# A change to a kernel

A Trainium2 kernel in Tile for eight cores. Each change is traced through the code before it is run; then its result is given, and at the end why.

## The inputs

From the reference program:

~~~python
kernel_name = 'mk_conv_preact_d1_conv_nchw256_294fd3'
_drawn_inputs = setup_float32
def setup_float32(seed: int = 0):
    np.random.seed(seed)
    _w = jnp.asarray
    def _rec_inputs():
        import jax
        import jax.numpy as jnp
        _gk = jax.random.key(0)
        x = -0.000125 + 0.9999 * jax.random.normal(jax.random.fold_in(_gk, 1), (32, 256, 64, 64), jnp.float32)
        return x
    x = _rec_inputs()
    def _L0_conv_setup():
        import jax, jax.numpy as jnp
        import numpy as np
        K = 3
        key = jax.random.key(0)
        k1, k2 = jax.random.split(key)
        B, CIN, COUT, L = (32, 256, 256, 64)
        x = jax.random.normal(k1, (B, CIN, L, L), dtype=jnp.float32)
        rng = jnp.sqrt(jnp.asarray(1.0 / (CIN * K * K), dtype=jnp.float32))
        weight = (jax.random.uniform(k2, (COUT, CIN, K, K), dtype=jnp.float32) - 0.5) * 2.0 * rng
        return {'x': x, 'weight': weight}
    _L0_conv_all = _L0_conv_setup()
    _L0_conv_in = {k: v for k, v in _L0_conv_all.items() if k in ('weight', )}
    del _L0_conv_all
    return {
        "x": x,
        "L0_conv_weight": _L0_conv_in["weight"],
    }
def setup_float32(seed=0):
    import zlib
    import numpy as np
    out = dict(_drawn_inputs(seed))
    spreads = {}
    factors = {}
    for name, (base, spread) in spreads.items():
        noise = np.random.default_rng([zlib.crc32(name.encode()), seed]).standard_normal(out[name].shape)
        drawn = base * np.exp(spread * noise) if base else spread * noise
        out[name] = jnp.asarray(drawn.astype(out[name].dtype))
    for name, factor in factors.items():
        out[name] = (out[name] * factor).astype(out[name].dtype)
    return out
def setup_inputs():
    return {k: jnp.asarray(v).astype(jnp.bfloat16) for k, v in setup_float32(0).items()}
~~~

## The kernel

This version passes the check below.

~~~python
import concourse.bass as bass
from concourse import mybir
from concourse.libnrt import ArmIdentity, fabric_of
ET = mybir.EngineType
POOL, SP = ET.Pool, ET.SP
AF = mybir.ActivationFunctionType
OP = mybir.AluOpType
BF = mybir.dt.bfloat16
FH = mybir.dt.float16
F32 = mybir.dt.float32
N = 128
ARMS = [ArmIdentity(k, n=N) for k in range(N)]
PA = {a.logical: a.pa for a in ARMS}
W66 = 66
VP = 2 + 8 * W66 + 2
TORDER = [1, 2, 3, 4, 0, 5]
PLANE = {1: 0, 3: 1, 2: 2, 4: 3, 0: 4, 5: 5}
ESCALE = {0: 1.0, 1: -1.0 / 6, 2: -1.0 / 6, 3: 1.0 / 6, 4: 1.0 / 6, 5: 1.0}
TPOS = {1: 0, 2: 1, 3: 2, 4: 3, 0: 4, 5: 5}
NIMG = 4
SL = 2
UNITS = [(0, j // 8, j, 4) for j in (0, 4, 8, 12)]
for _i in range(1, NIMG):
    UNITS += [(_i, 0, 0, 8), (_i, 1, 8, 8)]
BG = {
    0: {5: ["n010"]}, 1: {2: ["n011"], 5: ["q100"]}, 2: {2: ["q101"], 5: ["q110"]}, 3: {2: ["s1-0"], 5: ["q111"]},
    4: {0: ["s1-1"]}, 5: {0: ["r1--"], 1: ["n100"], 4: ["n101"]}, 6: {2: ["n110"], 5: ["q200"]},
    7: {2: ["n111"], 5: ["q201"]}, 8: {0: ["q210"], 2: ["q211"], 4: ["s2-0", "s2-1"]},
    9: {0: ["r2--"], 1: ["n200"], 3: ["n201"], 5: ["q300"]}, 10: {0: ["n210"], 2: ["n211"], 4: ["q301"]},
    11: {1: ["q310"], 3: ["q311"]}, 12: {1: ["s3-0"], 3: ["s3-1"]},
    13: {0: ["r3--"], 1: ["n300"], 3: ["n301"]}, 14: {1: ["n310"], 3: ["n311"]},
}
def input_shard_spec():
    return {"x": (("core_a", "core_b", "hbm"), None, None, None)}
def kernel(tc, ins, outs):
    nc = tc.nc
    x, w, out = ins["x"], ins["L0_conv_weight"], outs[0]
    fab = fabric_of("TRN2")
    act, dve, gps, pe = nc.scalar, nc.vector, nc.gpsimd, nc.tensor
    with (
        tc.sbuf_pool(name="cst", bufs=1) as cst,
        tc.sbuf_pool(name="st", bufs=2) as stp,
        tc.sbuf_pool(name="mb", bufs=2) as mbp,
        tc.sbuf_pool(name="rs", bufs=3) as rsp,
        tc.psum_pool(name="ps", bufs=8) as psp,
    ):
        recv = [[cst.tile([128, 2048], BF, name=f"recv{r}_{s}") for s in range(SL)] for r in range(7)]
        U = cst.tile([128, 2, 2, 3, 6, 128], BF, name="U")
        xs = [cst.tile([128, 2, 32, 64], BF, name=f"x{i}") for i in range(6)]
        xpad = [cst.tile([128, 2, 36, W66], FH, name=f"xpad{h}") for h in range(2)]
        V = [cst.tile([128, 2, 6, VP], FH, name=f"V{i}") for i in range(2)]
        junk = cst.tile([128, 2048], BF, name="junk")
        tmp = cst.tile([128, 64 * W66], FH, name="tmp")
        Gm = cst.tile([128, 128], F32, name="Gm")
        Gb = cst.tile([128, 128], BF, name="Gb")
        eye = cst.tile([128, 128], BF, name="eye")
        ek = [V[1][:, 0, i, 2:514].bitcast(BF) for i in range(3)]
        e4 = V[1][:, 0, 3, 2:130].bitcast(BF)
        one = cst.tile([128, 1], F32, name="one")
        xr = {(i, h): xs[(2 * i + h) % 6] for i in range(NIMG) for h in range(2)}
        wraw = []
        def load_w(cob):
            t = mbp.tile([128, 6, 512], BF, name="Mb")[:].rearrange("p a b -> p (a b)")[:, 0:2304]
            nc.sync.dma_start(t, w[cob * 128:(cob + 1) * 128].rearrange("o i a b -> o (i a b)"))
            wraw.append(t.rearrange("p (i k) -> p i k", k=9))
        def load(img, h):
            for cb in range(2):
                nc.sync.dma_start(xr[img, h][:, cb], x[img, cb * 128:(cb + 1) * 128, h * 32:(h + 1) * 32, :])
        def body(cc):
            rs = [[cc.sems[r * SL + s] for s in range(SL)] for r in range(7)]
            cs = [cc.sems[7 * SL + s] for s in range(SL)]
            load_w(0)
            load(0, 0)
            load(0, 1)
            load_w(1)
            for img in (1, 2):
                load(img, 0)
                load(img, 1)
            dve.memset(one[:], 1.0)
            dve.memset(junk[:, 0:512], 0.0)
            act.activation(one[:], one[:], AF.Sqrt)
            gps.memset(eye[:], 1.0)
            gps.affine_select(out=eye[:], in_=eye[:], compare_op=OP.is_equal, fill=0.0, base=0,
                              pattern=[[-1, 128]], channel_multiplier=1)
            gps.memset(Gm[:], 0.125 / 4096)
            g3 = Gm[:].rearrange("p (g e) -> p g e", e=8)
            gps.affine_select(out=g3, in_=g3, compare_op=OP.is_ge, fill=0.0, base=0,
                              pattern=[[-8, 16], [0, 8]], channel_multiplier=1)
            gps.affine_select(out=g3, in_=g3, compare_op=OP.is_ge, fill=0.0, base=7,
                              pattern=[[8, 16], [0, 8]], channel_multiplier=-1)
            for h in range(2):
                zr = 0 if h == 0 else 33
                gps.memset(xpad[h][:, :, zr, :], 0.0)
                gps.memset(xpad[h][:, :, 34:36, :], 0.0)
                gps.memset(xpad[h][:, :, :, 64:66], 0.0)
            for v in V:
                gps.memset(v[:, :, :, 0:2], 0.0)
                gps.memset(v[:, :, :, VP - 2:VP], 0.0)
            coef = [[1, 1, .25, .25], [1, -1, .5, -.5], [1, 1, 1, 1]]
            for ky in range(3):
                for t in range(4):
                    dve.tensor_scalar(ek[ky][:, t * 128:(t + 1) * 128], eye[:], float(coef[ky][t]), None, OP.mult)
            dve.tensor_scalar(e4, eye[:], 0.25, None, OP.mult)
            dve.tensor_copy(Gb[:], Gm[:])
            warm = psp.tile([128, 512], F32, name="M")
            for _ in range(9):
                pe.matmul(warm[:], lhsT=junk[:, 0:128], rhs=junk[:, 0:512], start=True, stop=True)
            def prep_u(cob, cb, kxs=range(3)):
                for kx in kxs:
                    lw = [wraw[cob][:, cb * 128:(cb + 1) * 128, ky * 3 + kx] for ky in range(3)]
                    pa = psp.tile([128, 512], F32, name="M")
                    for ky in range(3):
                        pe.matmul(pa[:], lhsT=lw[ky], rhs=ek[ky], start=(ky == 0), stop=(ky == 2))
                    pb = psp.tile([128, 512], F32, name="M")
                    pe.matmul(pb[:, 0:128], lhsT=lw[0], rhs=e4, start=True, stop=True)
                    pe.matmul(pb[:, 128:256], lhsT=lw[2], rhs=eye[:], start=True, stop=True)
                    act.activation(U[:, cb, cob, kx, 0:4, :].rearrange("p t c -> p (t c)"), pa[:], AF.Copy)
                    act.activation(U[:, cb, cob, kx, 4:6, :].rearrange("p t c -> p (t c)"), pb[:, 0:256], AF.Copy)
            stat = {}
            def new_stat(img):
                stat[img] = dict(
                    acc=stp.tile([128, 2, 3], F32, name="acc"),
                    mean=stp.tile([128, 2], F32, name="mean"),
                    pm={})
            def flat(img, h, cb):
                return xr[img, h][:, cb].rearrange("p a b -> p (a b)")
            def square(img, cb, col, src, on_dve=False):
                if img not in stat:
                    new_stat(img)
                a = stat[img]["acc"][:, cb, col:col + 1]
                o = junk[:, 0:src.shape[1]]
                if on_dve:
                    dve.scalar_tensor_tensor(tmp[:, 0:src.shape[1]].bitcast(BF), src, 1.0, src, OP.mult, OP.mult, accum_out=a)
                else:
                    act.activation(o, src, AF.Square, accum_out=a)
            def sums(img, h, cb):
                pm = stat[img]["pm"]
                if cb not in pm:
                    pm[cb] = psp.tile([128, 512], F32, name="M")
                src = flat(img, h, cb)
                for q in range(4):
                    pe.matmul(pm[cb][:], lhsT=Gb[:], rhs=src[:, q * 512:(q + 1) * 512],
                              start=(h == 0 and q == 0), stop=(h == 1 and q == 3))
            def mean(img, cb, on_dve=False):
                o = stat[img]["mean"][:, cb:cb + 1]
                if on_dve:
                    dve.tensor_reduce(out=o, in_=stat[img]["pm"][cb][:], op=OP.add, axis=mybir.AxisListType.X)
                else:
                    act.activation(junk[:, 0:512], stat[img]["pm"][cb][:], AF.Copy, accum_out=o)
            def stat_mm(img, cols):
                s = stat[img]
                s["ps"] = psp.tile([128, 512], F32, name="M")
                for cb in range(2):
                    for c in range(cols[cb]):
                        pe.matmul(s["ps"][:, cb:cb + 1], lhsT=Gm[:], rhs=s["acc"][:, cb, c:c + 1],
                                  start=(c == 0), stop=(c == cols[cb] - 1))
            def stat_var(img):
                s = stat[img]
                s["var"] = var = stp.tile([128, 2], F32, name="var")
                dve.tensor_tensor(var[:], s["mean"][:], s["mean"][:], OP.mult)
                dve.tensor_tensor(var[:], s["ps"][:, 0:2], var[:], OP.subtract)
                dve.tensor_scalar(var[:], var[:], 0.0, 1e-5, OP.max, OP.add)
            def stat_rstd(img):
                s = stat[img]
                s["rstd"] = stp.tile([128, 2], F32, name="rstd")
                s["nb"] = stp.tile([128, 2], F32, name="nb")
                act.activation(s["var"][:], s["var"][:], AF.Sqrt)
                dve.reciprocal(s["rstd"][:], s["var"][:])
                dve.scalar_tensor_tensor(s["nb"][:], s["mean"][:], -1.0, s["rstd"][:], OP.mult, OP.mult)
            def norm(img, h, cb, ra, rb, on_dve=False):
                s = stat[img]
                while ra < rb:
                    r0 = ra + 32 * h - 1
                    hh = r0 // 32
                    m = min(rb - ra, 32 * (hh + 1) - r0)
                    o = xpad[h][:, cb, ra:ra + m, 0:64]
                    i = xr[img, hh][:, cb, r0 - 32 * hh:r0 - 32 * hh + m, :]
                    if on_dve:
                        dve.tensor_scalar(o, i, s["rstd"][:, cb:cb + 1], s["nb"][:, cb:cb + 1], OP.mult, OP.add)
                    else:
                        act.activation(o, i, AF.Identity, scale=s["rstd"][:, cb:cb + 1], bias=s["nb"][:, cb:cb + 1])
                    ra += m
            def transform(u, v, c0, nb):
                img, h, j0, n = u
                R = 4 * (j0 - 8 * h)
                cs_ = slice(c0, c0 + nb)
                rows = lambda a: xpad[h][:, cs_, a:a + 4 * n, :]
                quad = lambda t: t.rearrange("p c (j k) w -> p c j k w", k=4)
                fl = lambda t: t.rearrange("p c r w -> p c (r w)")
                fk = lambda t: t.rearrange("p c j k w -> p c j (k w)")
                vo = lambda t: v[:, cs_, t, 2:2 + n * W66].rearrange("p c (j w) -> p c j w", w=W66)
                D = scratch("D", nb, n, 4)
                E = scratch("E", nb, n, 2)
                BA = scratch("BA", nb, n, 2)
                Df = D.rearrange("p c j k w -> p c (j k) w")
                dve.tensor_scalar(fk(E), fk(quad(rows(R + 1))[:, :, :, 0:2]), 4.0, None, OP.mult)
                dve.tensor_tensor(fl(Df), fl(rows(R + 2)), fl(rows(R)), OP.subtract)
                dve.tensor_tensor(fk(BA), fk(quad(rows(R + 3))[:, :, :, 0:2]), fk(E), OP.subtract)
                D2 = scratch("E", nb, n, 1)[:, :, :, 0, :]
                dve.tensor_scalar(D2, D[:, :, :, 1], 2.0, None, OP.mult)
                dve.tensor_scalar(fk(D[:, :, :, 0:2]), fk(D[:, :, :, 0:2]), 4.0, None, OP.mult)
                b, a = BA[:, :, :, 0, :], BA[:, :, :, 1, :]
                dve.tensor_tensor(vo(1), a, b, OP.add)
                dve.tensor_tensor(vo(2), a, b, OP.subtract)
                dve.tensor_tensor(vo(3), D[:, :, :, 2], D2, OP.add)
                dve.tensor_tensor(vo(4), D[:, :, :, 2], D2, OP.subtract)
                dve.tensor_tensor(vo(0), D[:, :, :, 2], D[:, :, :, 0], OP.subtract)
                dve.tensor_tensor(vo(5), D[:, :, :, 3], D[:, :, :, 1], OP.subtract)
            def scratch(name, nb, n, k):
                o = {"D": 0, "E": 32, "BA": 48}[name] * W66
                return tmp[:, o:o + nb * n * k * W66].rearrange("p (c j k w) -> p c j k w", c=nb, k=k, w=W66)
            late = []
            def background(item):
                kind, img, h, cb = item[0], int(item[1]), item[2], int(item[3].replace("-", "0"))
                if kind == "r":
                    stat_rstd(img)
                elif kind == "q":
                    square(img, cb, int(h), flat(img, int(h), cb))
                elif kind == "n":
                    norm(img, int(h), cb, 1 - int(h), 34 - int(h))
                else:
                    for hh in range(2):
                        sums(img, hh, cb)
                    mean(img, cb)
                    if cb == 1:
                        stat_mm(img, (2, 2))
                        late.append(lambda: stat_var(img))
            def group(u, cob, v, work):
                img, h, j0, n = u
                mb = mbp.tile([128, 6, 512], BF, name="Mb")
                for idx, t in enumerate(TORDER):
                    ps = psp.tile([128, 512], F32, name="M")
                    i = 0
                    o3 = ps[:, 0:n * 64].rearrange("p (j w) -> p j w", w=64)
                    if t in (0, 5):
                        r = 4 * j0 - 32 * h + (3 if t == 5 else 0)
                        pe.matmul(o3, lhsT=eye[:], rhs=xr[img, h][:, cob, r:r + 4 * n - 3:4, :], start=True, stop=False)
                        i = 1
                    for cb in range(2):
                        for kx in range(3):
                            rhs = v[:, cb, t, 1 + kx:1 + kx + n * W66].rearrange("p (j w) -> p j w", w=W66)[:, :, 0:64]
                            pe.matmul(o3,
                                      lhsT=U[:, cb, cob, kx, TPOS[t], :],
                                      rhs=rhs, start=(i == 0), stop=(cb == 1 and kx == 2))
                            i += 1
                    act.activation(mb[:, PLANE[t], 0:n * 64], ps[:, 0:n * 64], AF.Copy, scale=ESCALE[t])
                    for item in work.get(idx, ()):
                        background(item)
                return mb
            def output(u, cob, mb):
                img, h, j0, n = u
                F = n * 64
                Wt = tmp[:, 0:7 * 512].bitcast(BF).rearrange("p (k f) -> p k f", k=7)
                res = rsp.tile([128, 2048], BF, name="res")
                dve.tensor_tensor(Wt[:, 0:2, 0:F], mb[:, 0:2, 0:F], mb[:, 2:4, 0:F], OP.add)
                dve.tensor_tensor(Wt[:, 5:7, 0:F], mb[:, 0:2, 0:F], mb[:, 2:4, 0:F], OP.subtract)
                dve.tensor_scalar(Wt[:, 3, 0:F], Wt[:, 1, 0:F], 4.0, None, OP.mult)
                dve.tensor_scalar(Wt[:, 2, 0:F], Wt[:, 6, 0:F], 2.0, None, OP.mult)
                dve.tensor_scalar(Wt[:, 4, 0:F], Wt[:, 6, 0:F], 8.0, None, OP.mult)
                p = Wt[:, 0:1, 0:F].broadcast_to([128, 2, F])
                q = Wt[:, 5:6, 0:F].broadcast_to([128, 2, F])
                dve.tensor_tensor(Wt[:, 1:4:2, 0:F], Wt[:, 1:4:2, 0:F], p, OP.add)
                dve.tensor_tensor(Wt[:, 2:5:2, 0:F], Wt[:, 2:5:2, 0:F], q, OP.add)
                rv = res[:, 0:4 * F].rearrange("p (j k w) -> p k j w", k=4, w=64)
                lr = 4 * j0 - 32 * h
                xv = xr[img, h][:, cob, lr:lr + 4 * n, :].rearrange("p (j k) w -> p k j w", k=4)
                yv = Wt[:, :, 0:F].rearrange("p k (j w) -> p k j w", w=64)
                mv = mb[:, 4:6, 0:F].rearrange("p k (j w) -> p k j w", w=64)
                dve.tensor_tensor(rv[:, 0:4:3], yv[:, 1:5:3], mv, OP.add)
                dve.tensor_tensor(rv[:, 1:3], yv[:, 2:4], xv[:, 1:3], OP.add)
                return res
            stage = [0]
            def exchange(u, cob, res, last):
                img, h, j0, n = u
                k = stage[0]
                stage[0] += 1
                s = k % SL
                F = 4 * n * 64
                def dst(r):
                    return out[4 * r + img, cob * 128:(cob + 1) * 128, 4 * j0:4 * (j0 + n), :].rearrange("c a b -> c (a b)")
                for arm in tc.SwitchCoreId([POOL, SP], n=N):
                    rank = arm.logical % 8
                    me = arm.pa
                    if rank == 0:
                        nc.sync.dma_start(dst(0), res[:, 0:F])
                        for r in range(1, 8):
                            src = PA[arm.logical + r]
                            nd = fab.get_dma_mask(src.rid, int(src.se_id), me.rid, int(me.se_id)).bit_count()
                            cc.wait_inc(rs[r - 1][s], nd, acquire=[recv[r - 1][s][:]])
                            nc.sync.dma_start(dst(r), recv[r - 1][s][:, 0:F])
                            if k >= 1 and not last:
                                o = 1 - s
                                m = fab.get_dma_mask(me.rid, int(me.se_id), src.rid, int(src.se_id))
                                m &= -m
                                cc.remote_sem_update(cs[o], pid=src.pnc, routing_id=src.rid, dma_engine_mask=m,
                                                     release=[recv[r - 1][o][:]])
                    else:
                        t = PA[arm.logical - rank]
                        m = fab.get_dma_mask(me.rid, int(me.se_id), t.rid, int(t.se_id))
                        if k >= SL:
                            cc.wait_inc(cs[s], 1, block_collective=True)
                        cc.remote_dma(recv[rank - 1][s][:, 0:F], res[:, 0:F], remote_sem=rs[rank - 1][s],
                                      pid=t.pnc, routing_id=t.rid, dma_engine_mask=m)
            square(0, 0, 0, flat(0, 0, 0), on_dve=True)
            square(0, 1, 0, flat(0, 0, 1), on_dve=True)
            prep_u(0, 0)
            sums(0, 0, 0)
            sums(0, 0, 1)
            square(0, 0, 1, flat(0, 1, 0))
            sums(0, 1, 0)
            square(0, 1, 1, flat(0, 1, 1)[:, 0:1280], on_dve=True)
            square(0, 1, 2, flat(0, 1, 1)[:, 1280:2048])
            mean(0, 0, on_dve=True)
            sums(0, 1, 1)
            mean(0, 1)
            stat_mm(0, (2, 3))
            stat_var(0)
            stat_rstd(0)
            prep_u(0, 1)
            for cb in range(2):
                norm(0, 0, cb, 1, 19, on_dve=True)
            transform(UNITS[0], V[0], 0, 2)
            for cb in range(2):
                prep_u(1, cb)
            for cb in range(2):
                norm(0, 0, cb, 19, 34, on_dve=True)
            for ui, u in enumerate(UNITS):
                img, h, j0, n = u
                nxt = UNITS[ui + 1] if ui + 1 < len(UNITS) else None
                for cob in range(2):
                    k = stage[0]
                    mb = group(u, cob, V[ui % 2], BG.get(k, {}))
                    if nxt and nxt[3] == 8:
                        transform(nxt, V[(ui + 1) % 2], cob, 1)
                    elif nxt and cob == 0:
                        transform(nxt, V[(ui + 1) % 2], 0, 2)
                    while late:
                        late.pop(0)()
                    res = output(u, cob, mb)
                    if k in (3, 7):
                        load(3, k // 4)
                    exchange(u, cob, res, nxt is None and cob == 1)
        with tc.collective(
            replica_groups=[list(range(8))],
            shared_outs=[recv[r][s][:] for r in range(7) for s in range(SL)],
            sems=8 * SL,
        ) as cc:
            with tc.manual_schedule(engines={ET.PE, ET.Activation, ET.DVE, POOL, SP}):
                body(cc)
~~~

## The check

Each version is built for the chip and then run in the instruction-level simulator with its race detector on. The run must end, and the outputs must be finite and agree with the reference within bounds. A version can fail by a data race, a semaphore race, a deadlock, NaN or inf, wrong values, a read of memory that it has not written, or a refusal by the build. The simulator fills memory that was never written with NaN and refuses most reads of bytes that still belong to an earlier tile. Tile gives a tile its slot at its first write; tiles of one tag take their slots in the order in which the code first writes them, while other ready work may be reordered; a deadlock over slots is found when the kernel is built.

## Change 1, to the kernel above

~~~diff
--- before.py
+++ after.py
@@ -18,18 +18,17 @@
 ESCALE = {0: 1.0, 1: -1.0 / 6, 2: -1.0 / 6, 3: 1.0 / 6, 4: 1.0 / 6, 5: 1.0}
 TPOS = {1: 0, 2: 1, 3: 2, 4: 3, 0: 4, 5: 5}
 NIMG = 4
-SL = 2
-UNITS = [(0, j // 8, j, 4) for j in (0, 4, 8, 12)]
+SL = 4
+NR = 4
+UNITS = [(i, j // 8, j, NR) for i in range(NIMG) for j in range(0, 16, NR)]
+BG = {0: {0: ["n010"], 3: ["n011"]}}
+def _bg(k, i, item):
+    BG.setdefault(k, {}).setdefault(i, []).append(item)
 for _i in range(1, NIMG):
-    UNITS += [(_i, 0, 0, 8), (_i, 1, 8, 8)]
-BG = {
-    0: {5: ["n010"]}, 1: {2: ["n011"], 5: ["q100"]}, 2: {2: ["q101"], 5: ["q110"]}, 3: {2: ["s1-0"], 5: ["q111"]},
-    4: {0: ["s1-1"]}, 5: {0: ["r1--"], 1: ["n100"], 4: ["n101"]}, 6: {2: ["n110"], 5: ["q200"]},
-    7: {2: ["n111"], 5: ["q201"]}, 8: {0: ["q210"], 2: ["q211"], 4: ["s2-0", "s2-1"]},
-    9: {0: ["r2--"], 1: ["n200"], 3: ["n201"], 5: ["q300"]}, 10: {0: ["n210"], 2: ["n211"], 4: ["q301"]},
-    11: {1: ["q310"], 3: ["q311"]}, 12: {1: ["s3-0"], 3: ["s3-1"]},
-    13: {0: ["r3--"], 1: ["n300"], 3: ["n301"]}, 14: {1: ["n310"], 3: ["n311"]},
-}
+    _k = 8 * (_i - 1)
+    for _d, _p, _t in ((0, 5, "q00"), (1, 5, "q01"), (2, 2, "q10"), (2, 5, "q11"), (2, 5, "s-0"), (3, 2, "s-1"),
+                       (4, 0, "r--"), (4, 2, "n00"), (5, 2, "n01"), (6, 2, "n10"), (7, 2, "n11")):
+        _bg(_k + _d, _p, _t[0] + str(_i) + _t[1:])
 def input_shard_spec():
     return {"x": (("core_a", "core_b", "hbm"), None, None, None)}
 def kernel(tc, ins, outs):
@@ -40,11 +39,10 @@
     with (
         tc.sbuf_pool(name="cst", bufs=1) as cst,
         tc.sbuf_pool(name="st", bufs=2) as stp,
-        tc.sbuf_pool(name="mb", bufs=2) as mbp,
-        tc.sbuf_pool(name="rs", bufs=3) as rsp,
+                tc.sbuf_pool(name="rs", bufs=6) as rsp,
         tc.psum_pool(name="ps", bufs=8) as psp,
     ):
-        recv = [[cst.tile([128, 2048], BF, name=f"recv{r}_{s}") for s in range(SL)] for r in range(7)]
+        recv = [[cst.tile([128, 1024], BF, name=f"recv{r}_{s}") for s in range(SL)] for r in range(7)]
         U = cst.tile([128, 2, 2, 3, 6, 128], BF, name="U")
         xs = [cst.tile([128, 2, 32, 64], BF, name=f"x{i}") for i in range(6)]
         xpad = [cst.tile([128, 2, 36, W66], FH, name=f"xpad{h}") for h in range(2)]
@@ -58,9 +56,10 @@
         e4 = V[1][:, 0, 3, 2:130].bitcast(BF)
         one = cst.tile([128, 1], F32, name="one")
         xr = {(i, h): xs[(2 * i + h) % 6] for i in range(NIMG) for h in range(2)}
+        mbs = cst.tile([128, 4, 6, 256], BF, name="mbs")
         wraw = []
         def load_w(cob):
-            t = mbp.tile([128, 6, 512], BF, name="Mb")[:].rearrange("p a b -> p (a b)")[:, 0:2304]
+            t = mbs[:, 2 * cob:2 * cob + 2].rearrange("p s a b -> p (s a b)")[:, 0:2304]
             nc.sync.dma_start(t, w[cob * 128:(cob + 1) * 128].rearrange("o i a b -> o (i a b)"))
             wraw.append(t.rearrange("p (i k) -> p i k", k=9))
         def load(img, h):
@@ -180,7 +179,11 @@
                     else:
                         act.activation(o, i, AF.Identity, scale=s["rstd"][:, cb:cb + 1], bias=s["nb"][:, cb:cb + 1])
                     ra += m
-            def transform(u, v, c0, nb):
+            def vslot(ui):
+                return V[ui // 2 % 2], 2 + (ui % 2) * NR * W66
+            def transform(ui, c0, nb):
+                u = UNITS[ui]
+                v, vo0 = vslot(ui)
                 img, h, j0, n = u
                 R = 4 * (j0 - 8 * h)
                 cs_ = slice(c0, c0 + nb)
@@ -188,7 +191,7 @@
                 quad = lambda t: t.rearrange("p c (j k) w -> p c j k w", k=4)
                 fl = lambda t: t.rearrange("p c r w -> p c (r w)")
                 fk = lambda t: t.rearrange("p c j k w -> p c j (k w)")
-                vo = lambda t: v[:, cs_, t, 2:2 + n * W66].rearrange("p c (j w) -> p c j w", w=W66)
+                vo = lambda t: v[:, cs_, t, vo0:vo0 + n * W66].rearrange("p c (j w) -> p c j w", w=W66)
                 D = scratch("D", nb, n, 4)
                 E = scratch("E", nb, n, 2)
                 BA = scratch("BA", nb, n, 2)
@@ -210,6 +213,7 @@
                 o = {"D": 0, "E": 32, "BA": 48}[name] * W66
                 return tmp[:, o:o + nb * n * k * W66].rearrange("p (c j k w) -> p c j k w", c=nb, k=k, w=W66)
             late = []
+            stage = [0]
             def background(item):
                 kind, img, h, cb = item[0], int(item[1]), item[2], int(item[3].replace("-", "0"))
                 if kind == "r":
@@ -225,9 +229,11 @@
                     if cb == 1:
                         stat_mm(img, (2, 2))
                         late.append(lambda: stat_var(img))
-            def group(u, cob, v, work):
+            def group(ui, cob, work):
+                u = UNITS[ui]
+                v, vo0 = vslot(ui)
                 img, h, j0, n = u
-                mb = mbp.tile([128, 6, 512], BF, name="Mb")
+                mb = mbs[:, stage[0] % 4]
                 for idx, t in enumerate(TORDER):
                     ps = psp.tile([128, 512], F32, name="M")
                     i = 0
@@ -238,7 +244,7 @@
                         i = 1
                     for cb in range(2):
                         for kx in range(3):
-                            rhs = v[:, cb, t, 1 + kx:1 + kx + n * W66].rearrange("p (j w) -> p j w", w=W66)[:, :, 0:64]
+                            rhs = v[:, cb, t, vo0 - 1 + kx:vo0 - 1 + kx + n * W66].rearrange("p (j w) -> p j w", w=W66)[:, :, 0:64]
                             pe.matmul(o3,
                                       lhsT=U[:, cb, cob, kx, TPOS[t], :],
                                       rhs=rhs, start=(i == 0), stop=(cb == 1 and kx == 2))
@@ -250,8 +256,8 @@
             def output(u, cob, mb):
                 img, h, j0, n = u
                 F = n * 64
-                Wt = tmp[:, 0:7 * 512].bitcast(BF).rearrange("p (k f) -> p k f", k=7)
-                res = rsp.tile([128, 2048], BF, name="res")
+                Wt = tmp[:, 0:7 * 256].bitcast(BF).rearrange("p (k f) -> p k f", k=7)
+                res = rsp.tile([128, 1024], BF, name="res")
                 dve.tensor_tensor(Wt[:, 0:2, 0:F], mb[:, 0:2, 0:F], mb[:, 2:4, 0:F], OP.add)
                 dve.tensor_tensor(Wt[:, 5:7, 0:F], mb[:, 0:2, 0:F], mb[:, 2:4, 0:F], OP.subtract)
                 dve.tensor_scalar(Wt[:, 3, 0:F], Wt[:, 1, 0:F], 4.0, None, OP.mult)
@@ -269,8 +275,7 @@
                 dve.tensor_tensor(rv[:, 0:4:3], yv[:, 1:5:3], mv, OP.add)
                 dve.tensor_tensor(rv[:, 1:3], yv[:, 2:4], xv[:, 1:3], OP.add)
                 return res
-            stage = [0]
-            def exchange(u, cob, res, last):
+            def exchange(u, cob, res):
                 img, h, j0, n = u
                 k = stage[0]
                 stage[0] += 1
@@ -288,8 +293,8 @@
                             nd = fab.get_dma_mask(src.rid, int(src.se_id), me.rid, int(me.se_id)).bit_count()
                             cc.wait_inc(rs[r - 1][s], nd, acquire=[recv[r - 1][s][:]])
                             nc.sync.dma_start(dst(r), recv[r - 1][s][:, 0:F])
-                            if k >= 1 and not last:
-                                o = 1 - s
+                            if k >= 1 and k - 1 + SL < 2 * len(UNITS):
+                                o = (k - 1) % SL
                                 m = fab.get_dma_mask(me.rid, int(me.se_id), src.rid, int(src.se_id))
                                 m &= -m
                                 cc.remote_sem_update(cs[o], pid=src.pnc, routing_id=src.rid, dma_engine_mask=m,
@@ -319,27 +324,23 @@
             prep_u(0, 1)
             for cb in range(2):
                 norm(0, 0, cb, 1, 19, on_dve=True)
-            transform(UNITS[0], V[0], 0, 2)
+            transform(0, 0, 2)
             for cb in range(2):
                 prep_u(1, cb)
             for cb in range(2):
                 norm(0, 0, cb, 19, 34, on_dve=True)
             for ui, u in enumerate(UNITS):
-                img, h, j0, n = u
-                nxt = UNITS[ui + 1] if ui + 1 < len(UNITS) else None
                 for cob in range(2):
                     k = stage[0]
-                    mb = group(u, cob, V[ui % 2], BG.get(k, {}))
-                    if nxt and nxt[3] == 8:
-                        transform(nxt, V[(ui + 1) % 2], cob, 1)
-                    elif nxt and cob == 0:
-                        transform(nxt, V[(ui + 1) % 2], 0, 2)
+                    mb = group(ui, cob, BG.get(k, {}))
+                    if cob == 0 and ui + 1 < len(UNITS):
+                        transform(ui + 1, 0, 2)
                     while late:
                         late.pop(0)()
                     res = output(u, cob, mb)
                     if k in (3, 7):
                         load(3, k // 4)
-                    exchange(u, cob, res, nxt is None and cob == 1)
+                    exchange(u, cob, res)
         with tc.collective(
             replica_groups=[list(range(8))],
             shared_outs=[recv[r][s][:] for r in range(7) for s in range(SL)],
~~~

### Trace

1. The diff, hunk by hunk:
- SL goes 2→4; UNITS becomes 16 units of n=4 (32 stages, formerly 20); BG is generated per image.
- Pool `mb` is dropped; `rs` has bufs=6; `recv` is 28 tiles of 1024.
- `mbs` [128,4,6,256] replaces the Mb tiles; `load_w` uses halves of it.
- `vslot` packs two units into each V buffer; `transform` writes at `vo0`.
- `stage` moves up; `group` takes `mbs[:, stage[0] % 4]` and reads V at `vo0 - 1 + kx`.
- `output` shrinks Wt to f=256 and res to 1024.
- `exchange` grants `o = (k - 1) % SL` under a new condition.
- The main loop issues `transform(ui + 1, 0, 2)` at cob 0.

2. Space. recv was 14·4096 = 57344 bytes and is 28·2048 = 57344. Mb was 2·6144 = 12288; mbs is 4·6·256·2 = 12288. res was 3·4096 and is 6·2048. Growth is zero. PSUM still has one tag of 8 banks.

3. Does `load_w` fit, and who overwrites it? `mbs[:, 2 * cob:2 * cob + 2]` holds 3072 contiguous elements, of which 2304 are taken. cob 0 owns slots 0–1, cob 1 slots 2–3. The first overwrite is the ACT copy of stage 0 into slot 0, after every `prep_u` in program order. Same-tile overlap makes that write wait for the PE reads. Stage k+4 rewrites slot k%4 after `output` of stage k has read it, again a tracked dependency.

4. V layout. VP = 532. Even units write 2..265, odd units 266..529. Does an odd unit read a wrong left pad? With kx=0 it starts at 265, which is column 65 of the even unit's last row (2+198+65 = 265). That comes from xpad columns 64:66, memset to zero, and every transform combination of zeros is zero. An even unit with kx=0 reads element 1, memset. With kx=2 an odd unit's last read is 266+1+198+63 = 528, and its slice ends at 531, within 532. An even unit's last read is 264. The padding is right.

5. V reuse. Units 0,1 use V[0]; 2,3 V[1]; 4,5 V[0]. `transform(4)` is issued at ui=3, after groups of units 0 and 1, so neither data nor element 265 is replaced early. ek and e4 live in V[1]; its first transform is unit 2 at stage 2, after all `prep_u`. The unit 1 transform goes to V[0] 266.., disjoint from what unit 0 reads.

6. Background against transforms. Image i has base K=8(i-1). `transform(4i)` is at stage 8i-2 = K+6; n00 is at K+4 and n01 at K+5, both earlier. `transform(4i+2)` is at 8i+2, after n10 at K+6 and n11 at K+7. Is xpad overwritten too early? xpad[0] of image i-1 is last read by unit 4(i-1)+1's transform at K, before n00 at K+4. xpad[1] is last read at K+4, before n10 at K+6. For image 0, n010 and n011 run in stage 0 and `transform(2)` comes at stage 2. Each is in program order.

7. Row bounds. n=4 and R=16 give `rows(R+3)` 19..34, within 36. Row 34 is memset and row 33 is normed for h=0 and memset for h=1. The eye operand's largest slice is 16+3 to 32 step 4: four rows, matching n.

8. Statistics. The strings expand as "q"+"1"+"00", "s1-0", "r1--", as `background` parses them. All four q items precede or share the list ahead of s-0 at K+2; s-1 at K+3 runs `stat_mm` with (2,2). `stat_var` runs from `late` at the end of K+3, before r at K+4. Could ACT and DVE wait in a circle? The Sqrt waits for `stat_var`, which DVE reaches before `output(K+3)`; n00 waits for the reciprocal, queued behind that output, which needs from ACT only group K+3's copies. No circle. stp has two slots: image 2 takes image 0's at stage 8, whose last norm was at stage 0.

9. Loads of image 3. xs[0] and xs[1] were image 0's halves. Units 0,1 occupy stages 0–3, units 2,3 stages 4–7. `load(3, 0)` comes after `output` of stage 3 and `load(3, 1)` after stage 7. The h=1 norm, which borrows row 31 of half 0, was in stage 0. Image 3's first square is stage 16. The constants 3 and 7 still match.

10. Output. Wt is 7·256 two-byte elements, F=256; tmp keeps 4224. transform needs (32+16+16)·66 = 4224 exactly, the same n=4, nb=2 case. Tracked same-tile dependencies separate these two uses of tmp on DVE. res 4F = 1024 and dst covers 16 rows of 64 = 1024, contiguous.

11. Exchange counts. Senders wait `cs[s]` for k=4..31, 28 waits. Rank 0 grants when k≥1 and k-1+4<32, so k=1..28, 28 grants. k=1 grants o=0 for stage 4; k=15 grants slot 2 for stage 18; k=28 grants slot 3 for stage 31. Equal, one each. Sems: rs indices 0..27, cs 28..31, total 32 = `8 * SL`.

12. Can two increments meet one wait? Stage k+4's data on `rs[r-1][s]` needs the grant at rank 0's stage k+1, after its wait of stage k. The second grant on cs[s] likewise follows data the sender sent after its previous wait. Does recv get overwritten under a store? The grant carries `release=[recv[r - 1][o][:]]`, covering stage k-1's store. The Trainium skill warns about several DMAs in flight sharing a semaphore; here each slot and sender has its own, with one transfer outstanding.

13. Deadlock across cores. Rank 0's stage k needs sends of stage k, which need its grant at stage k-3. res with six slots waits for the send of k-6, which precedes. The chain always goes back in stage number.

14. Weighing. No fault was found. The riskiest new access is the odd unit's left tap at element 265, closed by the zero columns 64:66 that the even unit's transform carries into it; next is the four-slot grant, closed by the count of 28 against 28. The forecast is a pass, with residual risk in instruction volume and builder details not shown.

Verdict before the run: it passes the check (chance of passing: 88 in 100).

### Result

The version passed the check.

## Why change 1 passed

A near version failed with a data race:

~~~text
concourse.bass_interp.WorkerRaceCondition: Worker process crashed during simulation: 1 (exit code 1), 2 (exit code 1), 3 (exit code 1), 4 (exit code 1), 5 (exit code 1), 6 (exit code 1), 7 (exit code 1), 8 (exit code 1)
Worker 1 raised bass_rust.RaceCondition: Multi-core race on recv3_3_121: prior op issued by core 0, current op issued by core 4 (detected on core 0)
WRITE(recv3_3_121) without proper synchronization with prior op READ(recv3_3_121) that updates DMAHW4_88 to 96, but this WRITE only waited on DMAHW4_88 >= 80. The prior op is SDMA packets on HWDGE queue of SP (qSPDynamicHW) engines 0,1,2,3,4,5,6,7,8,9,10,11,12,13,14,15 (#44 on engine 0).
[cut]
~~~

From that version to this one:

~~~diff
--- before.py
+++ after.py
@@ -276,5 +276,5 @@
                 dve.tensor_tensor(rv[:, 1:3], yv[:, 2:4], xv[:, 1:3], OP.add)
                 return res
-            def exchange(u, cob, res, last):
+            def exchange(u, cob, res):
                 img, h, j0, n = u
                 k = stage[0]
@@ -294,6 +294,6 @@
                             cc.wait_inc(rs[r - 1][s], nd, acquire=[recv[r - 1][s][:]])
                             nc.sync.dma_start(dst(r), recv[r - 1][s][:, 0:F])
-                            if k >= 1 and not last:
-                                o = 1 - s
+                            if k >= 1 and k - 1 + SL < 2 * len(UNITS):
+                                o = (k - 1) % SL
                                 m = fab.get_dma_mask(me.rid, int(me.se_id), src.rid, int(src.se_id))
                                 m &= -m
@@ -341,5 +341,5 @@
                     if k in (3, 7):
                         load(3, k // 4)
-                    exchange(u, cob, res, ui == len(UNITS) - 1 and cob == 1)
+                    exchange(u, cob, res)
         with tc.collective(
             replica_groups=[list(range(8))],
~~~

The change could most easily have broken at the credit that rank 0 returns for a `recv` slot. With `SL = 4`, a sender at stage k waits on `cs[s]` with s = k % 4 and rewrites `recv[rank - 1][s]`, last used at stage k-4. So the credit issued at rank 0's stage k must name the slot of stage k-1: `o = (k - 1) % SL`, with `release=[recv[r - 1][o][:]]` ordering it after that slot's store to `out`. The guard `k - 1 + SL < 2 * len(UNITS)` gives credits at k = 1 to 28, one for each of the 28 waits at stages 4 to 31.

The near version kept `o = 1 - s`, which is right only for two slots. With four, s = 0, 1, 2, 3 gives o = 1, 0, -1, -2, that is slots 1, 0, 3, 2. At a stage with s = 2 it credits slot 3 before that round's store from slot 3 is issued, so the release covers only older reads. That fits the message: core 4's WRITE to `recv3_3_121` waited for `DMAHW4_88 >= 80`, while core 0's READ by SP's DMA brings it to 96, one DMA increment of 16 later. The deciding rule comes from the code and the message.

On a chip. No chip run of this version is shown, and a pass in the simulator leaves that open.

The trace in hindsight. The forecast was right. Step 11 decided it: 28 credits against 28 waits, with k=1 crediting slot 0 for stage 4 and k=28 slot 3 for stage 31; step 12 tied the release to stage k-1's store.

In step 7 the bounds 19 to 34 are right, and row 34 lies only in the unused part of that slice: `quad(...)[:, :, :, 0:2]` of `rows(R + 3)` reads up to row 32.

The pass settles the V packing of step 4 and the statistics order of step 8 for the simulator.

To carry over. When a ring of receive slots grows from two, recompute which slot each credit names, check that its release covers the last read of that same slot, and count credits against the senders' waits.
